# A change to a kernel

A Trainium2 kernel in raw Bass. Each change is traced through the code before it is run; then its result is given, and at the end why.

## The inputs

From the reference program:

~~~python
kernel_name = 'mk_metaformer_d1_conv_nchw128_r2_5d9802'
~~~

The reference program's inputs, by name, type and shape:

~~~text
x: float32 [4, 64, 32, 32]
L0_conv_wq: float32 [64, 64]
L0_conv_wk: float32 [64, 64]
L0_conv_wv: float32 [64, 64]
L0_conv_rel_x: float32 [4, 7]
L0_conv_rel_y: float32 [4, 7]
L0_ffn_ffn_w1: float32 [33, 19, 64, 256]
L0_ffn_ffn_b1: float32 [33, 19, 256]
L0_ffn_ffn_w2: float32 [33, 19, 256, 64]
L0_ffn_ffn_b2: float32 [33, 19, 64]
L0_ffn_wq: float32 [33, 19, 64, 64]
L0_ffn_wk: float32 [33, 19, 64, 64]
L0_ffn_wv: float32 [33, 19, 64, 64]
L0_ffn_wo: float32 [33, 19, 64, 64]
L0_ffn_attn_mask: bool [33, 19]
L0_ffn_ffn_mask: bool [33, 19]
~~~

## The kernel

This version passes the check below. Parts that the changes do not touch are left out, as marked.

~~~python
from contextlib import ExitStack
import concourse.bass as bass
from concourse import mybir
F32 = mybir.dt.float32
F32R = mybir.dt.float32r
I32 = mybir.dt.int32
U32 = mybir.dt.uint32
U8 = mybir.dt.uint8
ALU = mybir.AluOpType
ACT = mybir.ActivationFunctionType
X = mybir.AxisListType.X
P = 128
C = 64
HH, WW = 32, 32
NPOS = HH * WW
COLS = 2 * NPOS
KS, PAD = 7, 3
HP, WP = HH + 2 * PAD, WW + 2 * PAD
BR, BC = 8, 16
KR, KC = BR + KS - 1, BC + KS - 1
NKEY = KR * KC
NCH, CH = 3, 103
NPAIR = 16
XROW, YROW = 64, 96
TX, TY = 32 + KC - 1, 32 + KR - 1
NBLK = NPOS // (BR * BC)
NB, NOPS, HID = 33, 19, 256
NTILE = 16
NT = 2 * NTILE
NKC = NPOS // P
# ... lines 31 to 39 stand in the diff
        def sb(name, shape, dt=F32):
            return ctx.enter_context(nc.sbuf_tensor(name, shape, dt))
        def sem(name):
            return ctx.enter_context(nc.semaphore(name))
        ps = ctx.enter_context(nc.psum_tensor("ps", [P, 8, 512], F32))
        eye = sb("eye", [P, P])
# ... lines 46 to 48 left out
        idle_in = sb("idle_in", [P, 512])
# ... lines 50 to 52 left out
        wqk = sb("wqk", [C, P])
        wqk_bd = sb("wqk_bd", [P, P])
        wq_nat = sb("wq_nat", [C, C])
        wk_nat = sb("wk_nat", [C, C])
        wv_bd = sb("wv_bd", [P, P])
        rel_tab = sb("rel_tab", [C, TX + TY])
# ... lines 59 to 63 left out
        x2 = sb("x2", [P, 2, HH, WW])
# ... lines 65 to 77 left out
        prob = sb("prob", [P, 2, 2, NCH * CH])
# ... lines 79 to 82 left out
        masks8 = sb("masks8", [NOPS, 2, NB], U8)
        kinds = sb("kinds", [NOPS, 2, NB])
        iota = sb("iota", [NOPS, NB])
# ... lines 86 to 91 left out
        twice_w = sb("twice_w", [P, P])
# ... lines 93 to 99 left out
        pr = late[:, COLS:2 * COLS].rearrange("p (n k) -> p n k", n=2)
        h_pad = late[:, 0:n_v].rearrange("p (a h w) -> p a h w", a=2, w=WP)
        h_in = h_pad[:, :, PAD:PAD + HH, PAD:PAD + WW]
        w1d = sb("w1d", [P, HID])
        w2p = sb("w2p", [P, W2COLS])
# ... lines 105 to 111 stand in the diff
            info_read ffn_done table_ready table_spilled table_loaded
            inv_ready aw_loaded fw_loaded fold_ready fold_a fold_d g_ready g_high g_low
            vo_ready vo_copied s_ready s_negmax s_exp s_rinv s_prob s_turned s_pt s_pv
            h_ready twice_set twice_ready twice_high twice_low key_high key_twin key_low key_low_twin
            hid_ready relu_act relu_dve hid_down summed stored""".split()
        S = {n: sem(n) for n in names}
        x_parts = [[x[2 * h + b2] for h in range(2)] for b2 in range(2)]
        o_parts = [[out[2 * h + b2].rearrange("c r w -> c (r w)") for h in range(2)] for b2 in range(2)]
        x2f = x2.rearrange("p a h w -> p (a h w)")
        block = ctx.enter_context(nc.Block())
# ... lines 122 to 130 stand in the diff
                return eng.snap(n_att, min_val=0, max_val=NB) + eng.snap(n_ffn, min_val=0, max_val=NB)
            def load_next():
                eng.wait_ge(S["table_loaded"], 16)
                eng.wait_ge(S["decided"], sections() + 1)
                eng.sem_inc(S["passed"], 1)
                eng.load(op, idx8[0:1, 0:1])
                at = (eng.snap(op, min_val=0, max_val=NOPS - 1) * (NB + 1)
                      + eng.snap(cur, min_val=0, max_val=NB))
                eng.load(entry, table[0:1, bass.ds(at, 1)])
                eng.sem_inc(S["info_read"], 1)
                eng.reg_alu(step, entry, 2, op=ALU.arith_shift_right)
                eng.reg_alu(am, entry, 1, op=ALU.bitwise_and)
# ... lines 143 to 162 stand in the diff
                    eng.reg_alu(stride, step, last, op=ALU.subtract)
                    eng.reg_mov(last, step)
            return load_next, run, sections
        @block.sync
# ... lines 167 to 174 stand in the diff
            sp.wait_ge(S["w_zeroed"], 1)
            for h in range(2):
                sp.dma_start(wv_bd[C * h:C * h + C, C * h:C * h + C], w_v).then_inc(S["w_loaded"], 16)
            for h in range(2):
                for y in range(2):
                    sp.dma_start(masks_in[C * h + 32 * y:C * h + 32 * y + 32, :],
                                 masks[C * y:C * y + 32, :]).then_inc(S["c_loaded"], 16)
            for h in range(2):
                sp.dma_start(onehot[C * h:C * h + C], key_onehot[:, 0:KR, :]).then_inc(S["k_loaded"], 16)
            sp.wait_ge(S["table_ready"], 1)
            sp.dma_start(next_steps, ahead_i[:]).then_inc(S["table_spilled"], 16)
            sp.wait_ge(S["table_spilled"], 16)
            sp.dma_start(table[:], next_steps.rearrange("p n -> (p n)").unsqueeze(0)
                         ).then_inc(S["table_loaded"], 16)
            def attention(a, f, ev, row):
                sp.wait_ge(S["fold_d"], a + 1)
                sp.dma_start(wa[:], attn_pack[bass.ds(row, 1)].rearrange("o c k d -> (o c) k d")
                             ).then_inc(S["aw_loaded"], 16)
            def feed_forward(a, f, ev, row):
                sp.wait_ge(S["ffn_done"], f + 1)
# ... lines 195 to 200 left out
            load_next, run, sections = routing(sp)
            load_next()
            run(attention, feed_forward)
            base = sp.snap(4 * sp.snap(sections()))
            for j in range(4):
                sp.wait_ge(S["summed"], base + j + 1)
                sp.sem_inc(S["passed"], 1)
                for h in range(2):
                    sp.dma_start(o_parts[j // 2][h][:, (j % 2) * 512:(j % 2) * 512 + 512],
                                 osum[C * h:C * h + C, j * 512:j * 512 + 512]).then_inc(S["stored"], 16)
            sp.wait_ge(S["stored"], 16 * 8)
        @block.gpsimd
        def _(pool):
            nc.gpsimd.memset(ones_c[:], 1.0)
# ... lines 215 to 221 stand in the diff
            nc.gpsimd.memset(qk_bd[:], 0.0)
            nc.gpsimd.memset(vo_bd[:], 0.0).then_inc(S["zeroed"], 1)
            for p in range(NPAIR):
                b2, hb, xb = p // 8, p % 8 // 2, p % 2
                pool.wait_ge(S["v_copied"], 2 * b2 + (1 if hb == 0 else 2))
# ... lines 227 to 241 left out
        def _(pe):
            def centre(j):
                nc.tensor.matmul(ps[:, j, :], centre_w[:], x2f[:, j * 512:j * 512 + 512],
                                 start=True, stop=True).then_inc(S["centred"], 1)
            def variance(k, j):
                pe.wait_ge(S["squared"], 4 * k + j + 1)
                if j >= 2:
                    pe.wait_ge(S["h_ready" if k else "normed"], j - 1)
                for s in range(4):
                    mm = nc.tensor.matmul(ps[32 * s:32 * s + 32, 4 + 2 * (j % 2), 0:P], mean_w[:, P:P + 32],
                                          sq[:, j * 512 + P * s:j * 512 + P * s + P], start=True, stop=True)
                mm.then_inc(S["var_ready"], 1)
            def spread(k, j):
                pe.wait_ge(S["inv_ready"], 4 * k + j + 1)
                for odd in range(2):
                    for r in range(2):
                        mm = nc.tensor.matmul(ps[:, 4 + 2 * (j % 2) + r, P * odd:P * odd + P],
# ... lines 259 to 264 stand in the diff
            pe.wait_ge(S["t_loaded"], 48)
            pe.wait_ge(S["eye_loaded"], 16)
            nc.tensor.transpose(ps[0:C, 5, 0:C], wqk[:, C:P], eye[0:C, 0:C]).then_inc(S["wk_turned"], 1)
            for h in range(2):
                nc.tensor.matmul(ps[C * h:C * h + C, 7, 0:TX + TY], wq_nat[:], rel_tab[:],
                                 start=True, stop=True)
            pe.wait_ge(S["wk_copied"], 1)
            for h in range(2):
                mm = nc.tensor.matmul(ps[C * h:C * h + C, 7, P:P + C], wq_nat[:], wk_nat[:],
                                      start=True, stop=True)
            mm.then_inc(S["tab_ready"], 1)
            def queries(j):
                pe.wait_ge(S["normed"], j + 1)
                r0 = 16 * (j % 2)
                nc.tensor.matmul(ps[:, QBANK[j], :], wqk_bd[:], h_in[:, j // 2, r0:r0 + 16, :],
                                 start=True, stop=True).then_inc(S["q_ready"], 1)
            def values(j):
                pe.wait_ge(S["normed"], 3)
                r0 = 16 * (j % 2)
                nc.tensor.matmul(ps[:, VBANK[j], :], wv_bd[:], h_in[:, j // 2, r0:r0 + 16, :],
                                 start=True, stop=True).then_inc(S["v_ready"], 1)
            def biases(a, half):
                pe.wait_ge(S["normed"], 2 + 2 * a)
                bank = BBANK[2 * a + half]
# ... lines 289 to 292 left out
                for i in range(8):
                    c = 8 * half + i
                    for h in range(2):
# ... lines 296 to 298 left out
                        mm = nc.tensor.matmul(by_row[C * h + 32:C * h + C, :, :, i, :],
# ... lines 300 to 302 left out
                mm.then_inc(S["bias_ready"], 1)
            pe.wait_ge(S["centre_ready"], 1)
            pe.wait_ge(S["x0_loaded"], 32)
            centre(0)
            centre(1)
            variance(0, 0)
            pe.wait_ge(S["x1_loaded"], 32)
            centre(2)
# ... lines 311 to 331 stand in the diff
                if p >= 2:
                    pe.wait_ge(S["exp_done"], p - 1)
                for h in range(2):
                    nc.tensor.matmul(ps[:, 2 * xb + h, 0:NKEY], q_blk[C * h:C * h + C, a, blk, :],
                                     h_pad[C * h:C * h + C, a, BR * hb:BR * hb + KR, BC * xb:BC * xb + KC],
                                     start=True, stop=False)
                for h in range(2):
                    mm = nc.tensor.matmul(ps[:, 2 * xb + h, 0:NKEY], b_blk[C * h:C * h + C, a, blk, :],
                                          onehot[C * h:C * h + C, :, 0:KC], start=False, stop=True)
                mm.then_inc(S["scores_ready"], 1)
            def turn_values(p):
                pp = p % 2
                pe.wait_ge(S["v_staged"], p + 1)
                if p > 0:
                    pe.wait_ge(S["vk_copied"], p)
                for c in range(NCH):
                    mm = nc.tensor.transpose(ps[0:CH, 6, c * P:c * P + P],
                                             v_st[:, pp, c * CH:c * CH + CH], eye[:])
                mm.then_inc(S["v_turned"], 1)
            def turn_probs(p):
                pp = p % 2
                pe.wait_ge(S["probs_ready"], p + 1)
                if p > 0:
                    pe.wait_ge(S["pt_copied"], p)
                for h in range(2):
                    for c in range(NCH):
                        mm = nc.tensor.transpose(ps[0:CH, 4 + h, c * P:c * P + P],
                                                 prob[:, pp, h, c * CH:c * CH + CH], eye[:])
                mm.then_inc(S["probs_turned"], 1)
            def mix(p):
                pp = p % 2
                pe.wait_ge(S["pt_copied"], p + 1)
                pe.wait_ge(S["vk_copied"], p + 1)
                if p > 0:
                    pe.wait_ge(S["mixed"], p)
                for c in range(NCH):
                    for h in range(2):
                        mm = nc.tensor.matmul(ps[C * h:C * h + C, 7, 0:P],
                                              v_key[0:CH, pp, c, C * h:C * h + C],
# ... lines 371 to 412 stand in the diff
            def turn_row(bank, src=h2):
                nc.tensor.transpose(ps[0:1, bank, 0:P], src[:, 0:1], eye[:]).then_inc(S["row_turned"], 1)
            turn_probs(14)
            turn_row(1, x2f)
            turn_values(15)
            centre(0)
            mix(14)
            turn_probs(15)
            pe.wait_ge(S["decided"], 1)
            centre(1)
            centre(2)
            mix(15)
            variance(1, 0)
# ... lines 426 to 433 stand in the diff
            variance(1, 3)
            spread(1, 2)
            spread(1, 3)
            def attention(a, f, ev, row):
                base = pe.snap(NT * a)
                chunks = pe.snap(4 * pe.snap(a + f))
# ... lines 440 to 442 left out
                for h in range(2):
                    nc.tensor.matmul(ps[C * h:C * h + C, 2, 0:C], wa[:, 0, :], wa[:, 1, :],
                                     start=True, stop=True)
                    mm = nc.tensor.matmul(ps[C * h:C * h + C, 3, 0:C], wa[:, 2, :], wa[:, 3, :],
                                          start=True, stop=True)
                mm.then_inc(S["fold_ready"], 1)
                def twice(c, bank):
                    for h in range(2):
                        mm = nc.tensor.matmul(ps[:, bank + h, :], twice_w[C * h:C * h + C, :],
                                              h2[C * h:C * h + C, c * 512:c * 512 + 512],
                                              start=True, stop=True)
                    mm.then_inc(S["twice_ready"], 1)
                def queries(b2, c):
                    if b2 == 1:
                        pe.wait_ge(S["g_low"], 8 * a + 4 + 2 * c)
                    s0 = b2 * NPOS + c * 512
                    nc.tensor.matmul(ps[:, GBANK[2 * b2 + c], :], qk_bd[:], h2[:, s0:s0 + 512],
                                     start=True, stop=True).then_inc(S["g_ready"], 1)
                def values(b2, cs, bank):
                    for i, c in enumerate(cs):
                        s0 = b2 * NPOS + c * P
                        mm = nc.tensor.matmul(ps[:, bank + i // 4, (i % 4) * P:(i % 4) * P + P],
                                              h2[:, s0:s0 + P], vo_bd[:], start=True, stop=True)
                    mm.then_inc(S["vo_ready"], 1)
                def tile_scores(n):
# ... lines 468 to 477 left out
                    if n >= 2:
                        pe.wait_ge(S["s_exp"], base + n - 1)
                    for c in range(2):
                        for part in range(2):
                            mm = nc.tensor.matmul(ps[:, 2 * h + c, :], g_st[:, b2, h, q0:q0 + P],
                                                  h_st[:, b2, h, part, c * 512:c * 512 + 512],
                                                  start=(part == 0), stop=(part == 1))
# ... lines 485 to 497 stand in the diff
                    pe.wait_ge(S["s_pt"], base + 2 * j + 2)
                    if j == 8:
# ... lines 500 to 502 left out
                    for c in range(NKC):
                        for h in range(2):
                            mm = nc.tensor.matmul(ps[C * h:C * h + C, 7, cols],
                                                  vk[:, g // 2, c, C * h:C * h + C],
                                                  prt[:, g % 2, h, c, cols],
                                                  start=(c == 0), stop=(c == NKC - 1))
                    if j % 4 == 3:
                        mm.then_inc(S["s_pv"], 1)
                pe.wait_ge(S["h_ready"], chunks + 4)
                twice(0, 4)
# ... lines 513 to 518 stand in the diff
                values(0, range(NKC), 4)
                for n in range(NT):
                    if n + 2 < NT:
                        tile_scores(n + 2)
                    if n == NT - 1:
                        mix(14)
# ... lines 525 to 527 left out
                    if n == 1:
                        queries(0, 1)
                    if n == 4:
                        queries(1, 0)
                    if n == 6:
                        queries(1, 1)
                    if n == 8:
                        pe.wait_ge(S["g_low"], 8 * a + 8)
                        values(1, range(4), 6)
# ... lines 537 to 543 stand in the diff
                mix(15)
            def feed_forward(a, f, ev, row):
                chunks = pe.snap(4 * pe.snap(a + f))
                pe.wait_ge(S["fw_loaded"], 48 * (f + 1))
                def up(t, c):
                    set0 = 4 * (t % 2)
                    pe.wait_ge(S["h_ready"], chunks + t + 1)
                    for h in range(2):
                        mm = nc.tensor.matmul(ps[:, set0 + 2 * h + c, :],
# ... lines 553 to 555 left out
                    mm.then_inc(S["hid_ready"], 1)
                def down(t):
                    set0, first = 4 * (t % 2), t // 2
                    for i in range(2):
# ... lines 560 to 562 left out
                        for h in range(2):
                            mm = nc.tensor.matmul(ps[C * h:C * h + C, set0 + first, :],
                                                  w2p[:, c * C:c * C + C], hid[t % 2][:, 2 * h + c, :],
                                                  start=(i == 0), stop=(i == 1))
                    mm.then_inc(S["hid_down"], 1)
# ... lines 568 to 580 left out
                pe.wait_ge(S["decided"], a + f + 2)
# ... lines 582 to 586 left out
        def _(act):
            def load_table(func):
                nc.scalar.activation(spare[:, 0:1], eps_c[:, 0:1], func)
            def square(k, j):
                act.wait_ge(S["centred"], 4 * k + j + 1)
                nc.scalar.activation(sq[:, j * 512:j * 512 + 512], ps[:, j, :],
                                     ACT.Square).then_inc(S["squared"], 1)
                nc.scalar.copy(xc[:, j * 512:j * 512 + 512], ps[:, j, :]).then_inc(S["centre_copied"], 1)
            def root(k, j):
# ... lines 596 to 609 stand in the diff
            act.wait_ge(S["w_zeroed"], 1)
            act.wait_ge(S["wk_turned"], 1)
            nc.scalar.copy(wk_nat[:], ps[0:C, 5, 0:C]).then_inc(S["wk_copied"], 1)
            act.wait_ge(S["tab_ready"], 1)
            for h in range(2):
                nc.scalar.copy(tabs[C * h:C * h + C, h, :], ps[C * h:C * h + C, 7, 0:TX + TY]
                               ).then_inc(S["tab_copied"], 1)
                nc.scalar.copy(wqk_bd[C * h:C * h + C, C * h:C * h + C], ps[C * h:C * h + C, 7, P:P + C]
                               ).then_inc(S["tab_copied"], 1)
# ... lines 619 to 624 left out
            for h in range(2):
                for y in range(2):
                    rows = slice(C * h + 32 * y, C * h + 32 * y + 32)
                    src = masks_in[rows, 0:BR].unsqueeze(2) if y else masks_in[rows, 0:BC].unsqueeze(1)
                    nc.scalar.copy(masks_xy[rows, :].rearrange("p (r c) -> p r c", c=BC),
                                   src.broadcast_to([32, BR, BC])).then_inc(S["masks_set"], 1)
# ... lines 631 to 634 left out
            def copy_queries(j):
                act.wait_ge(S["q_ready"], j + 1)
                r0 = 16 * (j % 2)
                nc.scalar.copy(q_map[:, j // 2, :, r0:r0 + 16, :].rearrange("p x r c -> p r x c"),
                               ps[:, QBANK[j], :].rearrange("p (r x c) -> p r x c", x=2, c=BC)
                               ).then_inc(S["q_copied"], 1)
            def copy_projected(j):
                act.wait_ge(S["v_ready"], j + 1)
                r0 = PAD + 16 * (j % 2)
                nc.scalar.copy(v_pad[:, j // 2, r0:r0 + 16, PAD:PAD + WW],
                               ps[:, VBANK[j], :].rearrange("p (r w) -> p r w", w=WW)
                               ).then_inc(S["v_copied"], 1)
            def exps(p):
                pp = p % 2
                act.wait_ge(S["negmax_ready"], p + 1)
                if p >= 2:
                    act.wait_ge(S["probs_turned"], p - 1)
                for h in range(2):
                    ins = nc.scalar.activation(prob[:, pp, h, 0:NKEY], ps[:, 2 * pp + h, 0:NKEY],
                                               ACT.Exp, bias=negmax[:, pp, h:h + 1],
                                               accum_out=rowsum[:, pp, h:h + 1])
                ins.then_inc(S["exp_done"], 1)
            def copy_turned(p):
                pp = p % 2
                act.wait_ge(S["probs_turned"], p + 1)
                if p >= 2:
                    act.wait_ge(S["pv_done"], p - 1)
                for h in range(2):
                    ins = nc.scalar.copy(prob_t[0:CH, pp, h, :, :],
# ... lines 664 to 679 stand in the diff
            copy_turned(14)
            load_table(ACT.Sqrt)
            copy_turned(15)
# ... lines 683 to 691 left out
            load_next, run, sections = routing(act)
            load_next()
            def attention(a, f, ev, row):
                base = act.snap(NT * a)
# ... lines 696 to 704 left out
                def copy_values(i, b2, c0, bank, banks):
                    act.wait_ge(S["vo_ready"], 3 * a + i + 1)
                    nc.scalar.copy(vk[:, b2, c0:c0 + 4 * banks, :],
                                   ps[:, bank:bank + banks, :].rearrange("p b (c d) -> p (b c) d", c=4)
                                   ).then_inc(S["vo_copied"], 1)
                def exps(n):
                    act.wait_ge(S["s_negmax"], base + n + 1)
                    if n >= 2:
                        act.wait_ge(S["s_turned"], base + n - 1)
                    nc.scalar.activation(pr[:, n % 2, :], ps[:, 2 * (n % 2):2 * (n % 2) + 2, :],
                                         ACT.Exp, bias=negmax[:, 0, n % 2:n % 2 + 1],
                                         accum_out=rowsum[:, 0, n % 2:n % 2 + 1]
                                         ).then_inc(S["s_exp"], 1)
# ... lines 718 to 727 left out
                for h in range(2):
                    ins = nc.scalar.mul(qk_bd[C * h:C * h + C, C * h:C * h + C],
                                        ps[C * h:C * h + C, 2, 0:C], SCALE)
                ins.then_inc(S["fold_a"], 1)
# ... lines 732 to 739 left out
                between = {0: lambda: (key_high(0, 0), key_high(0, 1)),
# ... lines 741 to 746 left out
                           10: lambda: (copy_values(2, 1, 4, 6, 1), key_low_twin(0, 0)),
                           11: lambda: key_low_twin(0, 1),
                           12: lambda: key_low_twin(1, 0), 13: lambda: key_low_twin(1, 1)}
                for n in range(NT):
                    if n + 1 < NT:
                        exps(n + 1)
                    act.wait_ge(S["s_turned"], base + n + 1)
# ... lines 754 to 761 stand in the diff
            def feed_forward(a, f, ev, row):
                act.wait_ge(S["fw_loaded"], 48 * (f + 1))
                def relu(t, i):
# ... lines 765 to 770 left out
                def store(t):
                    act.wait_ge(S["hid_down"], 4 * f + t + 1)
                    act.wait_ge(S["summed"], 4)
                    nc.scalar.activation(h2[:, t * 512:t * 512 + 512], ps[:, 4 * (t % 2) + t // 2, :],
                                         ACT.Identity, bias=w2p[:, 2 * C + 2:2 * C + 3]
                                         ).then_inc(S["h_ready"], 1)
# ... lines 777 to 784 left out
        def _(dve):
            nc.vector.memset(idle_in[:], 0.0).then_inc(S["idle_set"], 1)
# ... lines 787 to 792 left out
            nc.vector.tensor_tensor(centre_w[:], eye[:], mean_w[:, 0:P], ALU.subtract).then_inc(S["centre_ready"], 1)
            def make_table():
                steps = [0]
                def step(ins):
# ... lines 797 to 808 left out
                by, at = 1, 0
                while by < NB:
                    step(nc.vector.tensor_tensor(ahead[:, 1 - at, 0:NB], ahead[:, at, 0:NB],
                                                 ahead[:, at, by:by + NB], ALU.min))
                    by, at = 2 * by, 1 - at
                nc.vector.tensor_copy(ahead_i[:], ahead[:, at, 0:NB + 1]).then_inc(S["table_ready"], 1)
            def inverse(k, j):
                rstd = sq[:, j * 512:j * 512 + P]
                dve.wait_ge(S["std_ready"], 4 * k + j + 1)
                nc.vector.reciprocal(rstd, rstd).then_inc(S["inv_ready"], 1)
            def scale(k, j, done="normed"):
                at, bank = j * 512, 4 + 2 * (j % 2)
                dve.wait_ge(S["centre_copied"], 4 * k + j + 1)
                dve.wait_ge(S["spread_ready"], 4 * k + j + 1)
                if k == 0:
                    r0 = 16 * (j % 2)
                    dst = h_in[:, j // 2, r0:r0 + 16, :].rearrange("p (b r) w -> p b r w", b=2)
                else:
                    dst = h2[:, at:at + 512].rearrange("p (b r w) -> p b r w", b=2, w=WW)
                nc.vector.tensor_tensor(dst,
                                        xc[:, at:at + 512].rearrange("p (b r w) -> p b r w", b=2, w=WW),
# ... lines 830 to 845 stand in the diff
                nc.vector.tensor_tensor(
                    b_map[:, a, :, :, cols],
# ... lines 848 to 860 stand in the diff
                nc.vector.tensor_reduce(negmax[:, pp, :], ps[:, 2 * pp:2 * pp + 2, 0:NKEY], X, ALU.max,
                                        negate=True).then_inc(S["negmax_ready"], 1)
            def normalise(p):
# ... lines 864 to 867 left out
                for h in range(2):
                    ins = nc.vector.tensor_scalar(prob[:, pp, h, 0:NKEY], prob[:, pp, h, 0:NKEY],
                                                  rinv[:, pp, h:h + 1], None, ALU.mult)
                ins.then_inc(S["probs_ready"], 1)
            def copy_values(p):
                pp = p % 2
                dve.wait_ge(S["v_turned"], p + 1)
                if p >= 2:
                    dve.wait_ge(S["pv_done"], p - 1)
                nc.vector.tensor_copy(v_key[0:CH, pp, :, :],
                                      ps[0:CH, 6, 0:NCH * P].rearrange("p (c d) -> p c d", c=NCH)
                                      ).then_inc(S["vk_copied"], 1)
            def add_mixed(p):
                b2, hb, xb = p // 8, p % 8 // 2, p % 2
                dve.wait_ge(S["pv_done"], p + 1)
                win = x2[:, b2:b2 + 1, BR * hb:BR * hb + BR, BC * xb:BC * xb + BC]
                nc.vector.tensor_tensor(win, win,
                                        ps[:, 7, 0:P].rearrange("p (a r c) -> p a r c", a=1, c=BC),
                                        ALU.add).then_inc(S["mixed"], 1)
# ... lines 887 to 904 stand in the diff
                    dve.wait_ge(S["info_read"], readers * ev + readers)
                dve.sem_inc(S["passed"], 1)
                nc.vector.max(top8[:], ps[0:1, bank, 0:NOPS]).then_inc(S["op_max"], 1)
                dve.wait_ge(S["op_max"], n + 1)
                dve.sem_inc(S["passed"], 1)
                nc.vector.max_index(idx8[:], top8[:], ps[0:1, bank, 0:NOPS]).then_inc(S["decided"], 1)
# ... lines 911 to 923 left out
            load_next, run, sections = routing(dve)
            load_next()
            def attention(a, f, ev, row):
                base = dve.snap(NT * a)
                chunks = dve.snap(4 * dve.snap(a + f))
                def twice_low(c, h, bank):
                    s = slice(c * 512, c * 512 + 512)
                    dve.wait_ge(S["twice_high"], 4 * a + TWICE.index((c, h)) + 1)
                    nc.vector.tensor_tensor(h_st[:, 0, h, 1, s], ps[:, bank + h, :], h_f[:, 0, h, 0, s],
                                            ALU.subtract).then_inc(S["twice_low"], 1)
# ... lines 934 to 954 left out
                def split_key(c, h):
# ... lines 956 to 960 left out
                    nc.vector.tensor_tensor(h_st[rows, 1, h, 1, s], h2[rows, cols],
                                            h_f[rows, 1, h, 0, s], ALU.subtract).then_inc(S["key_low"], 1)
                def store(g):
                    s = slice(g * 512, g * 512 + 512)
                    dve.wait_ge(S["s_pv"], 4 * a + g + 1)
                    dve.wait_ge(S["summed"], 4)
                    nc.vector.tensor_copy(h2[:, s], ps[:, 7, :]).then_inc(S["h_ready"], 1)
                    dve.wait_ge(S["h_ready"], chunks + 5 + g)
                    nc.vector.tensor_tensor(osum[:, s], h2[:, s], x2f[:, s], ALU.add).then_inc(S["summed"], 1)
                dve.wait_ge(S["fold_ready"], a + 1)
                for h in range(2):
                    ins = nc.vector.tensor_copy(vo_bd[C * h:C * h + C, C * h:C * h + C],
                                                ps[C * h:C * h + C, 3, 0:C])
                ins.then_inc(S["fold_d"], 1)
# ... lines 975 to 982 left out
                between = {2: lambda: split_key(0, 0),
                           4: lambda: (query_low(0, 1, 0), query_low(0, 1, 1)),
                           5: lambda: (query_low(1, 0, 0), query_low(1, 0, 1)),
# ... lines 986 to 992 stand in the diff
                    normalise(n)
                    if n + 1 < NT:
                        maxima(n + 1)
# ... lines 996 to 1004 left out
            def feed_forward(a, f, ev, row):
# ... lines 1006 to 1030 left out
def constants():
# ... lines 1032 to 1048 left out
    for h in range(2):
        rows = slice(C * h, C * h + C)
        mean_mat[rows, rows] = 1.0 / C
        for slot in range(2):
            at = P + 32 * slot + 16 * slot + 8 * h
# ... lines 1054 to 1056 left out
    iotas = np.tile(4.0 * np.arange(NB, dtype=np.float32), (NOPS, 1))
    return key_onehot, masks, ident, mean_mat, spread_mat, iotas
def kernel(x, L0_conv_wq, L0_conv_wk, L0_conv_wv, L0_conv_rel_x, L0_conv_rel_y,
# ... lines 1060 to 1069 left out
    for c in range(C):
        d = c % (2 * half)
        table, rel, period, length, at = ((0, rel_x, KC, TX, 0) if d < half else (1, rel_y, KR, TY, TX))
# ... lines 1073 to 1084 left out
    key_onehot, masks, ident, mean_mat, spread_mat, iotas = constants()
# ... lines 1086 to 1106 left out
~~~

## The check

Each version is built for the chip and then run in the instruction-level simulator with its race detector on. The run must end, and the outputs must be finite and agree with the reference within bounds. A version can fail by a data race, a semaphore race, a deadlock, NaN or inf, wrong values, a read of memory that it has not written, or a refusal by the build. The simulator fills memory that was never written with NaN and refuses most reads of bytes that still belong to an earlier tile.

## Change 1, to the kernel above

~~~diff
--- before.py
+++ after.py
@@ -31,9 +31,10 @@
 SCALE = float(C) ** -0.5
 LN_C_EPS, LN_T_EPS = 1e-6, 1e-5
 GBANK = (2, 6, 6, 6)
-QBANK, VBANK, BBANK = (0, 1, 7, 7), (4, 5, 7, 7), (2, 3, 6, 7)
+QBANK, VBANK, BBANK = (0, 7, 7, 7), (6, 7, 7, 7), (2, 3, 7, 7)
 W2COLS = 2 * C + 2 + 1
 TWICE = ((0, 0), (1, 0), (0, 1), (1, 1))
+RING = 15
 def build(nc, x, w_qk, w_q, w_v, bias_tables, key_onehot, masks, ident, mean_mat, spread_mat, iotas,
           attn_mask, ffn_mask, attn_pack, ffn_w1, ffn_pack, out):
     with ExitStack() as ctx:
@@ -105,7 +106,7 @@
         hid = [arena[:, t * COLS:t * COLS + COLS].rearrange("p (a b) -> p a b", a=4) for t in range(2)]
         next_steps = nc.dram_tensor("next_steps", (NOPS, NB + 1), I32, kind="Internal").ap()
         names = """x0_loaded x1_loaded eye_loaded w_loaded c_loaded m_loaded t_loaded mean_loaded s_loaded zeroed w_zeroed eps_set
-            idle_set centre_ready centred centre_copied squared var_ready std_ready normed wk_turned wk_copied tab_ready tab_copied masks_set k_loaded q_ready q_copied
+            idle_set centre_ready centred centre_copied squared var_ready std_ready normed wk_turned wk_copied tab_ready tab_copied masks_set pads_set k_loaded q_ready q_copied
             v_ready v_copied bias_ready bias_added v_staged scores_ready
             negmax_ready exp_done rinv_ready probs_ready probs_turned pt_copied v_turned
             vk_copied pv_done mixed spread_ready row_turned dve_step op_max decided passed
@@ -122,9 +123,9 @@
         readers = 4
         def routing(eng):
             name = eng.engine.name
-            op, entry, step, cur, last, stride, am, fm, n_att, n_ffn, event = (
+            op, entry, step, cur, last, stride, am, fm, alone, n_att, n_ffn, event = (
                 eng.alloc_register(f"{name}_{k}")
-                for k in "op entry step cur last stride am fm n_att n_ffn event".split())
+                for k in "op entry step cur last stride am fm alone n_att n_ffn event".split())
             for reg in (n_att, n_ffn, event, cur):
                 eng.reg_mov(reg, 0)
             def sections():
@@ -143,20 +144,29 @@
                 eng.reg_alu(fm, entry, 2, op=ALU.bitwise_and)
                 eng.reg_add(cur, step, 1)
                 eng.reg_alu(cur, cur, NB, op=ALU.min)
+            def do_section(work, done):
+                work(eng.snap(n_att, min_val=0, max_val=NB),
+                     eng.snap(n_ffn, min_val=0, max_val=NB),
+                     eng.snap(event, min_val=0, max_val=NB),
+                     eng.snap(eng.snap(step, min_val=0, max_val=NB - 1) * NOPS
+                              + eng.snap(op, min_val=0, max_val=NOPS - 1)))
+                eng.reg_add(done, done, 1)
             def run_event(attention, feed_forward):
                 def section(mask, work, done):
                     with eng.If(eng.snap(mask, min_val=0, max_val=2) > 0):
-                        work(eng.snap(n_att, min_val=0, max_val=NB),
-                             eng.snap(n_ffn, min_val=0, max_val=NB),
-                             eng.snap(event, min_val=0, max_val=NB),
-                             eng.snap(eng.snap(step, min_val=0, max_val=NB - 1) * NOPS
-                                      + eng.snap(op, min_val=0, max_val=NOPS - 1)))
-                        eng.reg_add(done, done, 1)
+                        do_section(work, done)
                 section(am, attention, n_att)
                 section(fm, feed_forward, n_ffn)
                 eng.reg_add(event, event, 1)
                 load_next()
             def run(attention, feed_forward):
+                eng.reg_alu(alone, am, 1, op=ALU.logical_shift_left)
+                eng.reg_alu(alone, fm, alone, op=ALU.bitwise_and)
+                eng.reg_alu(alone, fm, alone, op=ALU.subtract)
+                with eng.If(eng.snap(alone, min_val=0, max_val=2) > 0):
+                    do_section(feed_forward, n_ffn)
+                    eng.reg_add(event, event, 1)
+                    load_next()
                 eng.reg_mov(last, step)
                 with eng.Fori(step, NB, stride):
                     run_event(attention, feed_forward)
@@ -167,8 +177,9 @@
         def _(sp):
             sp.dma_start(mean_w[:], mean_mat).then_inc(S["mean_loaded"], 16)
             sp.dma_start(x2[0:C, 0], x_parts[0][0]).then_inc(S["x0_loaded"], 16)
-            sp.dma_start(x2[0:C, 1], x_parts[1][0]).then_inc(S["x1_loaded"], 16)
             for r in range(2):
+                if r == 1:
+                    sp.dma_start(x2[0:C, 1], x_parts[1][0]).then_inc(S["x1_loaded"], 16)
                 for odd in range(2):
                     sp.dma_start(spread_w[C * r:C * r + C, odd, :],
                                  spread_mat[C * r:C * r + C, 2 * (2 * r + odd), :]).then_inc(S["s_loaded"], 16)
@@ -215,7 +226,10 @@
             nc.gpsimd.memset(wv_bd[:], 0.0)
             nc.gpsimd.memset(tabs[:], 0.0)
             nc.gpsimd.memset(wqk_bd[:], 0.0).then_inc(S["w_zeroed"], 1)
-            nc.gpsimd.memset(h_pad[:], 0.0)
+            pool.dma_start(masks8[:, 0, :], attn_mask).then_inc(S["m_loaded"], 16)
+            pool.dma_start(masks8[:, 1, :], ffn_mask).then_inc(S["m_loaded"], 16)
+            pool.dma_start(iota[:], iotas).then_inc(S["m_loaded"], 16)
+            nc.gpsimd.memset(h_pad[:], 0.0).then_inc(S["pads_set"], 1)
             nc.gpsimd.memset(v_pad[:], 0.0)
             nc.gpsimd.memset(v_st[:], 0.0)
             nc.gpsimd.memset(prob[:], 0.0)
@@ -259,6 +273,10 @@
                                               spread_w[C * r:C * r + C, odd, :],
                                               sq[C * r:C * r + C, j * 512:j * 512 + P], start=True, stop=True)
                 mm.then_inc(S["spread_ready"], 1)
+            def keep_busy(bank, n):
+                for i in range(n):
+                    nc.tensor.matmul(ps[:, bank, 0:256], idle_in[:, 0:P], idle_in[:, 0:256],
+                                     start=True, stop=True)
             pe.wait_ge(S["idle_set"], 1)
             for i in range(3):
                 nc.tensor.matmul(ps[:, 6, :], idle_in[:, 0:P], idle_in[:], start=True, stop=True)
@@ -311,21 +329,19 @@
             variance(0, 1)
             pe.wait_ge(S["s_loaded"], 64)
             spread(0, 0)
-            centre(3)
             pe.wait_ge(S["tab_copied"], 4)
             spread(0, 1)
+            centre(3)
             variance(0, 2)
             pe.wait_ge(S["centre_copied"], 1)
             queries(0)
-            variance(0, 3)
-            pe.wait_ge(S["centre_copied"], 2)
-            queries(1)
-            spread(0, 2)
             pe.wait_ge(S["centre_copied"], 3)
             biases(0, 0)
-            spread(0, 3)
+            variance(0, 3)
+            spread(0, 2)
             pe.wait_ge(S["centre_copied"], 4)
             biases(0, 1)
+            spread(0, 3)
             def scores(p):
                 a, hb, xb = p // 8, p % 8 // 2, p % 2
                 blk = 4 * xb + hb
@@ -371,42 +387,44 @@
                                               prob_t[0:CH, pp, h, c, :],
                                               start=(c == 0), stop=(c == NCH - 1))
                 mm.then_inc(S["pv_done"], 1)
-            pe.wait_ge(S["w_loaded"], 32)
-            values(0)
             pe.wait_ge(S["k_loaded"], 32)
-            pe.wait_ge(S["q_copied"], 2)
+            pe.wait_ge(S["q_copied"], 1)
             pe.wait_ge(S["bias_added"], 2)
             scores(0)
             scores(1)
+            pe.wait_ge(S["w_loaded"], 32)
+            pe.wait_ge(S["normed"], 4)
+            values(0)
+            queries(1)
+            turn_probs(0)
+            pe.wait_ge(S["v_copied"], 1)
+            turn_values(0)
+            pe.wait_ge(S["q_copied"], 2)
+            scores(2)
             values(1)
-            biases(1, 0)
+            turn_values(1)
             pe.wait_ge(S["v_copied"], 2)
-            turn_probs(0)
-            biases(1, 1)
-            pe.wait_ge(S["bias_added"], 3)
-            turn_values(0)
-            scores(2)
-            turn_values(1)
-            pe.wait_ge(S["bias_added"], 4)
             mix(0)
-            turn_probs(1)
-            scores(3)
-            turn_values(2)
-            mix(1)
-            for p in range(2, NPAIR - 2):
+            for p in range(1, NPAIR - 2):
                 turn_probs(p)
-                if p in (2, 3):
+                turn_values(p + 1)
+                if p < 7:
                     pe.wait_ge(S["mixed"], p)
-                    queries(p)
+                if p < 3:
+                    biases(1, p - 1)
+                if p in (3, 6):
+                    queries(2 + p // 6)
                 if p in (4, 5):
-                    pe.wait_ge(S["mixed"], p)
                     values(p - 2)
                 if p == 6:
+                    pe.wait_ge(S["q_copied"], 3)
+                if p == 10:
                     pe.wait_ge(S["q_copied"], 4)
                 scores(p + 2)
-                turn_values(p + 1)
-                if p in (2, 3):
-                    pe.wait_ge(S["q_copied"], p + 1)
+                if p < 3:
+                    pe.wait_ge(S["bias_added"], p + 2)
+                if p in (3, 6):
+                    pe.wait_ge(S["q_copied"], 3 + p // 6)
                 if p in (4, 5):
                     pe.wait_ge(S["v_copied"], p - 1)
                 mix(p)
@@ -426,8 +444,11 @@
             pe.wait_ge(S["mixed"], NPAIR)
             centre(3)
             variance(1, 1)
+            pe.wait_ge(S["centre_copied"], 5)
+            keep_busy(0, 3)
             spread(1, 0)
             spread(1, 1)
+            keep_busy(0, 3)
             variance(1, 2)
             load_next, run, sections = routing(pe)
             load_next()
@@ -485,13 +506,21 @@
                     mm.then_inc(S["s_ready"], 1)
                 def tile_turn(n):
                     pe.wait_ge(S["s_prob"], base + n + 1)
+                    bank, halves = 4, (0, 1)
                     if n == 0:
                         pe.wait_ge(S["vo_copied"], 3 * a + 1)
-                    else:
+                    elif n < RING:
                         pe.wait_ge(S["s_pt"], base + n)
-                    for c in range(NKC):
-                        mm = nc.tensor.transpose(ps[:, 4 + c // 4, (c % 4) * P:(c % 4) * P + P],
-                                                 pr[:, n % 2, c * P:c * P + P], eye[:])
+                    elif n % 2 == 1:
+                        bank, halves = 5, (1, 0)
+                    if n == RING:
+                        pe.wait_ge(S["decided"], a + f + 2)
+                    for i in halves:
+                        if n >= RING and i == halves[1]:
+                            pe.wait_ge(S["s_pt"], base + n)
+                        for c in range(4 * i, 4 * i + 4):
+                            mm = nc.tensor.transpose(ps[:, bank + i, (c % 4) * P:(c % 4) * P + P],
+                                                     pr[:, n % 2, c * P:c * P + P], eye[:])
                     mm.then_inc(S["s_turned"], 1)
                 def mix(j):
                     g, cols = j // 4, slice(j % 4 * P, j % 4 * P + P)
@@ -513,6 +542,7 @@
                 pe.wait_ge(S["fold_a"], a + 1)
                 queries(0, 0)
                 twice(1, 6)
+                keep_busy(0, 4)
                 tile_scores(0)
                 tile_scores(1)
                 pe.wait_ge(S["fold_d"], a + 2)
@@ -537,7 +567,7 @@
                     if n == 10:
                         pe.wait_ge(S["vo_copied"], 3 * a + 2)
                         values(1, range(4, NKC), 6)
-                    if n == 14:
+                    if n == 12:
                         pe.wait_ge(S["vo_copied"], 3 * a + 3)
                         pe.wait_ge(S["h_ready"], chunks + 5)
                         turn_row(6)
@@ -596,14 +626,11 @@
                 act.wait_ge(S["var_ready"], 4 * k + j + 1)
                 nc.scalar.activation(sq[:, j * 512:j * 512 + P], ps[:, 4 + 2 * (j % 2), 0:P], ACT.Sqrt,
                                      bias=eps_c[:, k:k + 1]).then_inc(S["std_ready"], 1)
-            act.dma_start(wq_nat[:], w_q).then_inc(S["t_loaded"], 16)
-            act.dma_start(wqk[:], w_qk).then_inc(S["t_loaded"], 16)
-            act.dma_start(rel_tab[:], bias_tables).then_inc(S["t_loaded"], 16)
             act.dma_start(eye[:], ident).then_inc(S["eye_loaded"], 16)
             act.dma_start(x2[C:P, 0], x_parts[0][1]).then_inc(S["x0_loaded"], 16)
-            act.dma_start(masks8[:, 0, :], attn_mask).then_inc(S["m_loaded"], 16)
-            act.dma_start(masks8[:, 1, :], ffn_mask).then_inc(S["m_loaded"], 16)
-            act.dma_start(iota[:], iotas).then_inc(S["m_loaded"], 16)
+            act.dma_start(wqk[:], w_qk).then_inc(S["t_loaded"], 16)
+            act.dma_start(wq_nat[:], w_q).then_inc(S["t_loaded"], 16)
+            act.dma_start(rel_tab[:], bias_tables).then_inc(S["t_loaded"], 16)
             act.dma_start(x2[C:P, 1], x_parts[1][1]).then_inc(S["x1_loaded"], 16)
             act.wait_ge(S["eps_set"], 1)
             load_table(ACT.Sqrt)
@@ -664,16 +691,18 @@
                                          ps[0:CH, 4 + h, 0:NCH * P].rearrange("p (c q) -> p c q", c=NCH))
                 ins.then_inc(S["pt_copied"], 1)
             copy_queries(0)
+            act.wait_ge(S["zeroed"], 1)
+            exps(0)
+            copy_projected(0)
+            exps(1)
             copy_queries(1)
-            act.wait_ge(S["zeroed"], 1)
-            copy_projected(0)
-            exps(0)
+            copy_turned(0)
+            exps(2)
             copy_projected(1)
-            exps(1)
-            for p in range(NPAIR - 2):
+            for p in range(1, NPAIR - 2):
                 copy_turned(p)
-                if p in (2, 3):
-                    copy_queries(p)
+                if p in (3, 6):
+                    copy_queries(2 + p // 6)
                 if p in (4, 5):
                     copy_projected(p - 2)
                 exps(p + 2)
@@ -754,8 +783,9 @@
                     if n % 8 == 0 and n >= 16:
                         act.wait_ge(S["s_pv"], 4 * a + n // 8 - 1)
                     q0 = (n // 2 % 4) * P
+                    bank = 5 if n >= RING and n % 2 == 1 else 4
                     nc.scalar.copy(prt[:, n // 8 % 2, n % 2, :, q0:q0 + P],
-                                   ps[:, 4:6, :].rearrange("p b (c q) -> p (b c) q", c=4)
+                                   ps[:, bank:bank + 2, :].rearrange("p b (c q) -> p (b c) q", c=4)
                                    ).then_inc(S["s_pt"], 1)
                     if n in between:
                         between[n]()
@@ -830,16 +860,12 @@
                                         ps[:, bank:bank + 2, 0:256].rearrange("p b (r w) -> p b r w", w=WW),
                                         ALU.mult).then_inc(S[done], 1)
             make_table()
-            dve.wait_ge(S["zeroed"], 1)
+            dve.wait_ge(S["pads_set"], 1)
             inverse(0, 0)
             inverse(0, 1)
             scale(0, 0)
             scale(0, 1)
             inverse(0, 2)
-            inverse(0, 3)
-            scale(0, 2)
-            scale(0, 3)
-            dve.wait_ge(S["masks_set"], 4)
             def add_bias(a, half):
                 dve.wait_ge(S["bias_ready"], 2 * a + half + 1)
                 cols = slice(8 * half, 8 * half + 8)
@@ -848,13 +874,12 @@
                     ps[:, BBANK[2 * a + half], :].rearrange("p (n r c) -> p n r c", r=BR, c=8),
                     masks_xy.rearrange("p (n r c) -> p n r c", n=1, r=BR)[:, :, :, cols]
                     .broadcast_to([P, NBLK, BR, 8]), ALU.add).then_inc(S["bias_added"], 1)
+            dve.wait_ge(S["masks_set"], 4)
             add_bias(0, 0)
+            inverse(0, 3)
+            scale(0, 2)
             add_bias(0, 1)
-            for h in range(2):
-                for at in range(2):
-                    ins = nc.vector.tensor_copy(twice_w[C * h:C * h + C, C * at:C * at + C],
-                                                eye[C * h:C * h + C, C * h:C * h + C])
-            ins.then_inc(S["twice_set"], 1)
+            scale(0, 3)
             def maxima(p):
                 pp = p % 2
                 dve.wait_ge(S["scores_ready"], p + 1)
@@ -887,18 +912,24 @@
             maxima(0)
             maxima(1)
             normalise(0)
-            add_bias(1, 0)
+            copy_values(0)
             normalise(1)
-            add_bias(1, 1)
-            copy_values(0)
             maxima(2)
             copy_values(1)
             add_mixed(0)
             for p in range(1, NPAIR - 2):
                 normalise(p + 1)
+                copy_values(p + 1)
+                if p < 3:
+                    add_bias(1, p - 1)
                 maxima(p + 2)
-                copy_values(p + 1)
                 add_mixed(p)
+                if p == 7:
+                    for h in range(2):
+                        for at in range(2):
+                            ins = nc.vector.tensor_copy(twice_w[C * h:C * h + C, C * at:C * at + C],
+                                                        eye[C * h:C * h + C, C * h:C * h + C])
+                    ins.then_inc(S["twice_set"], 1)
             def decide(n, bank, ev=None):
                 dve.wait_ge(S["row_turned"], n + 1)
                 if ev is not None:
@@ -986,7 +1017,7 @@
                            6: lambda: split_key(0, 1),
                            7: lambda: (query_low(1, 1, 0), query_low(1, 1, 1)),
                            10: lambda: (split_key(1, 0), split_key(1, 1)),
-                           11: lambda: store(0), 15: lambda: decide(a + f + 1, 6, ev),
+                           11: lambda: store(0), 13: lambda: decide(a + f + 1, 6, ev),
                            19: lambda: store(1), 26: lambda: store(2)}
                 normalise(0)
                 for n in range(1, NT, 2):
~~~

### Trace

1. Hunks in order.
- Constants: QBANK, VBANK, BBANK renumbered; RING = 15.
- Names: semaphore `pads_set`.
- Routing: register `alone`; `do_section`; a peeled feed-forward event before `Fori`.
- SP: the x1 load is issued later.
- Pool: three mask DMAs move in; `pads_set` on the `h_pad` memset.
- PE: `keep_busy`; prologue reordered; window loop starts at p=1; `keep_busy(0, 3)` twice, then `(0, 4)`; `tile_turn` rotates over banks 4-6; the row turn moves from n=14 to n=12.
- ACT: DMA order; window prologue; `prt` copy bank.
- DVE: waits `pads_set`, not `zeroed`; biases interleaved with scales; `twice_w` built at p=7; `decide` moves from 15 to 13.

2. Peeled event. With am=0, fm=2: alone = 0<<1 = 0, 2&0 = 0, 2-0 = 2, so it is taken. With am=1, fm=2: 2, 2&2 = 2, 2-2 = 0, not taken. With fm=0 the result is 0. So the snap range 0..2 holds. The four routing engines read the same entry and branch alike. The block adds 1 to n_ffn and event, then `load_next` waits `decided >= sections()+1` and increments `info_read`. After one peeled event that sum is 8, and `decide` with ev=1 waits 4*1+4 = 8. After it, step may equal NB. `Fori(step, NB, stride)` then starts at its bound, and even one trip would find both mask bits clear. `last` is set after the peel, so stride is right.

3. Dropped `zeroed` wait on DVE. DVE's scales write `h_pad`, covered by `pads_set`, which sits on that very memset. DVE touches `prob` only in `normalise`, behind exps, and ACT waits `zeroed` before exps(0) and before `copy_projected(0)`. `vo_bd` is written much later, after a chain through the same ACT wait. `v_st` belongs to Pool. Covered.

4. DMA moves. `m_loaded` still receives 3x16, `t_loaded` 48, `s_loaded` 64, `x1_loaded` 32. The masks keep their dtypes, so queue choice matters only to issue.

5. Opening PSUM banks on PE. Variance(0,2), bank 4, waits normed 1; queries(0), bank 0, waits centre_copied 1; biases(0,0), bank 2, waits 3; variance(0,3), bank 6, waits normed 2, meaning scale(0,1) has read 6 and 7; spread(0,2) takes 4/5 after normed 1; biases(0,1), bank 3, waits centre_copied 4; spread(0,3) takes 6/7. No bank is rewritten under a reader.

6. Does the DVE interleave cycle with PE? DVE: inverse(0,2), add_bias(0,0), inverse(0,3), scale(0,2), add_bias(0,1), scale(0,3). PE: biases(0,0), variance(0,3), spread(0,2) (inv_ready 3, available already), biases(0,1), spread(0,3) (inv_ready 4). Inverse(0,3) needs bias_ready 1 and the root of variance(0,3). Both precede on PE. There is no cycle here. `centre(3)` now follows spread(0,1), so ACT must not place square(0,3) before root(0,1). That ACT order is left out and cannot be checked. Whether `b_map` shares bytes with `xc` or `sq` is also in left-out lines.

7. First windows. scores(0) uses banks 0,1 after q_copied 1; scores(1) uses 2,3 after bias_added 2. Both use image rows below 16 only: keys span padded rows 0-13, image rows up to 10, and q rows 0-7 come from queries(0). copy_queries(1) writes rows 16-31, which are disjoint elements. `normed 4` guards values(0) on bank 6 and queries(1) on bank 7. turn_probs(0) on 4/5 follows that wait too. turn_values(0), bank 6, waits v_copied 1; values(1), bank 7, follows q_copied 2; mix(0), bank 7, waits v_copied 2.

8. Running the three queues. ACT: copy_queries(0), exps(0), copy_projected(0), exps(1), copy_queries(1), copy_turned(0), exps(2), copy_projected(1). DVE: maxima 0, 1, normalise(0), copy_values(0), normalise(1), maxima(2), copy_values(1), add_mixed(0). scores(2) needs exp_done 1, maxima(2) scores_ready 3, exps(2) negmax 3, and turn_values(1) vk_copied 1. Pool's p=1 needs v_copied 1 only, and p=2 needs v_copied 2, given before turn_values(2). Every wait is met by something already issued.

9. Window loop. p=1: turn_values(2) waits vk_copied 2; mixed 1 frees bank 7; biases(1,0) raises bias_ready to 3; DVE's add_bias(1,0) waits 3 and gives bias_added 3, which PE awaits before mix(1). p=2 gives 4. p=3: queries(2), q_copied 3. p=4, 5: values(2), (3), v_copied 3, 4. p=6: queries(3) after mixed 6, scores(8) with q_copied 3 (p 8-11 use rows 0-15), then q_copied 4. ACT uses the same p values and 2 + p//6. p=13: turn_values(14), scores(15), joined by turn_probs(14) outside. DVE's copy_values(p+1) waits pv_done p, from mix(p-1) of the previous trip. The order matches PE's. `twice_set` still comes once, at p=7.

10. `keep_busy`. Bank 0 in the second norm: centre_copied 5 marks ACT's copy of centre(0), after its square on the same bank. The data lives in `xc` afterward. In attention it follows `h_ready >= chunks+4`, so the previous section's stores are done, and tile_scores(0) restarts the bank with start=True from PE itself. `idle_in` is its own tensor [P,512], set under `idle_set`; slices 0:P and 0:256 fit.

11. Ring. n=14: banks 4,5 after s_pt 14. n=15: bank 6 (chunks 4-7) after decided, then bank 5 (0-3) after s_pt 15. n=16: bank 4, last read by copy 14, covered by that s_pt 15; bank 5 after s_pt 16. n=17: bank 6, read by copy 15, covered by s_pt 16; bank 5 after s_pt 17. n=31 is the same. ACT copies 5:7 for odd n>=15, else 4:6, and the chunk order agrees. The last matmul carries s_turned; the TensorE page of the Trainium skill states that matmuls complete in program order.

12. Bank 6 before n=15. At n=12 PE waits vo_copied 3a+3 and h_ready chunks+5, then turns the row. ACT's copy sits at n=10 and needs s_turned 11, already given. DVE's store(0) keeps slot 11 and needs mix(3), whose s_pt need is 8. The line calling mix is left out, but mix(14) at n=31 suggests mix(3) near n=9. PE has already issued tile_scores(14), enough for DVE slots 11 and 12. decide at 13 needs row_turned from n=12. tile_turn(15) waits decided; DVE needs at most exps(16), which asks for s_turned 15 from tile_turn(14). No cycle.

13. Section end. mix(15) waits s_pt base+32, so copy 31 has read banks 5,6 before the next `up` or `twice(1, 6)`.

14. Weighing. No fault stands in the printed lines. The riskiest new access is tile_turn(15) writing bank 6 beside `decide`, closed by `pe.wait_ge(S["decided"], a + f + 2)`. Residual doubt lies in the hidden ACT square/root order and the placement of `b_map`. The forecast is a pass.

Verdict before the run: it passes the check (chance of passing: 84 in 100).

### Result

The version passed the check.

## Why change 1 passed

A near version failed with a data race:

~~~text
RaceCondition: Single-core race (core 0)
WRITE(prob) without proper synchronization with prior op WRITE(prob) which is Pool instruction #15, but this WRITE is only synchronized with Pool instructions through #12.
Prior Instruction I-328 :  PL Memset out=[dt.float32@prob_set:[[1236, 128], [1, 1236]]] mode=Const constant=0 
Current Instruction I-2455 : ACT Activation wait:S[negmax_ready]>=1 out=[dt.float32@prob_set:[[1236, 128], [1, 308]], dt.float32@rowsum_set:[[4, 128], [1, 1]]] in=[dt.float32@ps_set:[[4096, 128], [1, 308]], dt.float32@negmax_set:[[4, 128], [1, 1]], 1, 0] func=ActivationFunctionType.Exp 
~~~

From that version to this one:

~~~diff
--- before.py
+++ after.py
@@ -692,6 +692,6 @@
                 ins.then_inc(S["pt_copied"], 1)
             copy_queries(0)
+            act.wait_ge(S["zeroed"], 1)
             exps(0)
-            act.wait_ge(S["zeroed"], 1)
             copy_projected(0)
             exps(1)
~~~

The easiest break is the first ACT write of `prob`. Pool zeroes `h_pad` and signals `pads_set`, then zeroes `v_pad`, `v_st` and `prob`, and signals `zeroed` only on the later `vo_bd` memset. The change makes DVE wait for `pads_set` alone, so the chain through DVE's `negmax_ready` no longer carries Pool's later memsets to ACT. What keeps it right is `act.wait_ge(S["zeroed"], 1)` standing before `exps(0)`.

The near version has the same wait one line lower, after `exps(0)`. Its message matches: the write by I-2455, an Exp waiting on `negmax_ready`, conflicts with the Pool Memset I-328 of `prob`, Pool #15. ACT is synchronised only through #12. Counting back from `prob` through `v_st` and `v_pad`, #12 is likely the `h_pad` memset that carries `pads_set`. Without the wait, a late memset could zero exponentials already written. Before the change, DVE's own `dve.wait_ge(S["zeroed"], 1)` and ACT's wait, placed ahead of `copy_projected(0)` and `exps(0)`, covered this. The deciding rule comes from the message: two writes to the same bytes by different engines need an ordering chain. The code supplies the chain.

On a chip. No chip run of this version is shown, and a pass in the simulator leaves that open.

The trace in hindsight. The forecast was right. Step 3 decided it: it asked what the dropped DVE wait had covered and answered with "ACT waits `zeroed` before exps(0)", the very line that the near version misplaces. Step 14 ranked `tile_turn(15)` as the riskiest access, while the near version's run points at `prob`. Step 6 left the ACT square and root order and the bytes of `b_map` open; the pass settles both for the checker. Step 12 placed mix(3) by a guess from mix(14), and its claim of no cycle also leans on left-out DVE and PE lines; the pass shows no hang there. The ring counts of step 11 and the window counts of steps 7 to 9 recount correctly.

To carry over. When a change replaces an engine's wait on a late memset signal with a wait on an earlier one, list every buffer zeroed between the two signals. For each, check that its first access on every engine, read or write, is ordered after its memset, here by a wait for the late signal, directly or through a chain that does not rest on the relaxed engine's wait, since that wait no longer carries it.
